# A change to a kernel

A Trainium2 kernel in raw Bass. Each change is traced through the code before it is run; then its result is given, and at the end why.

## The inputs

From the reference program:

~~~python
kernel_name = 'mk_macaron_d2_jaxref_r8_692c98'
~~~

The reference program's inputs, by name, type and shape:

~~~text
L0_attn_x: float32 [4, 1024, 128]
L0_attn_Wi: float32 [128, 128]
L0_attn_bi: float32 [128]
L0_attn_Wh: float32 [128, 128]
L0_attn_bh: float32 [128]
L0_ffn_w_up: float32 [512, 128]
L0_ffn_w_down: float32 [128, 512]
L1_attn_guidance_trajectories: float32 [64, 128]
L1_ffn_attn_mask: bool [512, 512]
L1_ffn_Wg: float32 [128, 16]
L1_ffn_Wq: float32 [16, 128, 64]
L1_ffn_bq: float32 [16, 64]
L1_ffn_Wkv: float32 [16, 128, 128]
L1_ffn_bkv: float32 [16, 128]
L1_ffn_Wo: float32 [16, 64, 128]
L1_ffn_bo: float32 [128]
L1_ffn_ln_g: float32 [128]
L1_ffn_ln_b: float32 [128]
~~~

## The kernel

This version passes the check below. Parts that the changes do not touch are left out, as marked.

~~~python
import math
from contextlib import ExitStack
import concourse.bass as bass
from concourse import mybir
fp32 = mybir.dt.float32
fp16 = mybir.dt.float16
bf16 = mybir.dt.bfloat16
ALU = mybir.AluOpType
ACT = mybir.ActivationFunctionType
P = 128
BATCH = 4
TIME = 1024
D = 128
FF = 512
BLOCKS = FF // P
STEPS = P // BATCH
TILES = TIME * BATCH // P
GUIDES = 64
WINDOW = 8
LN_EPS = 1e-5
RMS_EPS = 1e-8
MAG_EPS = 1e-6
WSUM_EPS = 1e-8
GUIDE = 0.4
HALF_MAX = 65504.0
LO = 2048.0
SHIFT_SLOT = 8
TAIL_DELAY = 6
def build(nc, x, wup_t, wdown_t, wi_t, wh_t, b_i, b_h, guides, ln_g, ln_b, ident32, ident16, diag_mask,
          window_mats, window_eps, out):
    ctx = ExitStack()
    with ctx:
        def sb(name, shape, dt=fp32):
            return ctx.enter_context(nc.sbuf_tensor(name, shape, dt))
        def bank(name, dt=fp32):
            return ctx.enter_context(nc.psum_tensor(name, [P, 512], dt))
        def sem(name):
            return ctx.enter_context(nc.semaphore(name))
        X = sb("X", [P, TILES * D])
        up_w = sb("up_w", [P, FF], fp16)
        down_w = sb("down_w", [P, BLOCKS * D], fp16)
        wh_parts = sb("wh_parts", [P, 3, P], bf16)
        wh_low = sb("wh_low", [P, P], fp16)
        wi_parts = sb("wi_parts", [P, 3, P], bf16)
        bias = sb("bias", [1, P])
# ... lines 46 to 78 left out
        guess = [sb(f"guess{i}", [P, P], fp16) for i in range(2)]
        h_lo = [sb(f"h_lo{i}", [P, P], fp16) for i in range(2)]
        h_near = [sb(f"h_near{i}", [P, P], fp16) for i in range(2)]
        xi16 = sb("xi16", [P, P], fp16)
        F = {}
# ... lines 84 to 119 left out
        Z = [bank("Z0"), bank("Z1")]
        HF = bank("HF")
        U = [bank("U0"), bank("U1")]
        ZP = bank("ZP")
        DN = bank("DN")
        TA = bank("TA")
        down_bank = {"pre": DN, "post": U[0]}
        T, A = TA[:, 0:P], TA[:, 2 * P:2 * P + D + 1]
        S = {}
# ... lines 129 to 143 left out
        z_ready, h_ready, hlo_ready = S["z"], S["h"], S["hlo"]
        near_ready, zp_ready, guess_ready = S["near"], S["zp"], S["guess"]
        block = ctx.enter_context(nc.Block())
        def after(eng, name, n):
            if isinstance(n, int) and n <= 0:
                return
            eng.wait_ge(S[name], n)
        def tile_of(t):
            return X[:, bass.ds(t * D, D)]
        def stages(r, only=None):
            if only:
                return tuple(only == s for s in ("pre", "first", "traj", "last"))
            if isinstance(r, int):
                return (r + 1 < TILES, 0 <= r - 1 < TILES, 0 <= r - 2 < TILES, 0 <= r - 3 < TILES)
            return True, True, True, True
        def after_recurrence():
            placed = [(k, TILES, "first", k) for k in range(STEPS)]
            for k in range(STEPS):
                late = TAIL_DELAY if k > SHIFT_SLOT else 0
                placed.append((k, TILES, "last", k))
                placed.append((k + late, TILES, "traj", k))
                placed.append((STEPS - 1 + TAIL_DELAY + k, TILES + 1, "last", k))
                placed.append((STEPS - 1 + late + k, TILES + 1, "traj", k))
                placed.append((2 * STEPS - 1 + TAIL_DELAY + k, TILES + 2, "last", k))
            rank = {(TILES, "first"): 0, (TILES, "last"): 1, (TILES, "traj"): 2, (TILES + 1, "last"): 3,
                    (TILES + 1, "traj"): 4, (TILES + 2, "last"): 5}
            return [(r, stage, k) for _, r, stage, k in sorted(placed, key=lambda e: (e[0], rank[e[1], e[2]]))]
        def pre_count(r):
            return min(r + 2, TILES) if isinstance(r, int) else r + 2
        @block.sync
        def _(sp):
# ... lines 175 to 215 left out
            def iteration(r, par):
                for k in range(STEPS):
                    moves(r, par, k)
            for r in range(2, TILES):
# ... lines 220 to 224 left out
        def _(pool):
# ... lines 226 to 250 left out
            def g_low(s, n, half):
                f = F[s]
                after(pool, s + f"g{half}", n)
                b = slice(2 * half, 2 * half + 2)
                nc.gpsimd.tensor_tensor(
                    f["g_parts"][:, b, 1, :], f["g"][:, half * 256:half * 256 + 256].rearrange("p (b c) -> p b c", b=2),
                    f["g_parts"][:, b, 0, :], ALU.subtract).then_inc(S[s + f"glo{half}"], 1)
            def root(dst, src, exponent, need, made, n):
                after(pool, need, n)
                nc.gpsimd.tensor_tensor(dst, src, exponent, ALU.pow).then_inc(S[made], 1)
# ... lines 261 to 310 left out
            def iteration(r, par):
                for k in range(STEPS):
                    fill(r, par, k)
            for r in range(-1, TILES):
# ... lines 315 to 318 left out
        def _(act):
            def step(r, par, k):
                cols = slice(BATCH * k, BATCH * k + BATCH)
                if r == 0 and k == 0:
                    act.wait_ge(S["xi"], 1)
                else:
                    act.wait_ge(z_ready, r * STEPS + k)
                nc.scalar.activation(HF[:, cols], Z[par][:, cols], ACT.Tanh).then_inc(h_ready, 1)
                nc.scalar.activation(h_near[par][:, cols], Z[par][:, cols], ACT.Tanh).then_inc(near_ready, 1)
            def foresee(r, par, k):
                cols = slice(BATCH * k, BATCH * k + BATCH)
                act.wait_ge(zp_ready, r * STEPS + (k + 1))
                nc.scalar.activation(guess[par][:, cols], ZP[:, cols], ACT.Tanh).then_inc(guess_ready, 1)
            def high(dst, src, need, made, n, scale=1.0):
                after(act, need, n)
                nc.scalar.activation(dst, src, ACT.Copy, scale=scale).then_inc(S[made], 1)
            def gelu_high(s, n, half):
                after(act, s + f"up{half}", n)
                nc.scalar.activation(F[s]["g_parts"][:, 2 * half:2 * half + 2, 0, :],
                                     U[half][:, 0:256].rearrange("p (b c) -> p b c", b=2), ACT.Gelu)
            def gelu_full(s, n, half):
                nc.scalar.activation(F[s]["g"][:, half * 256:half * 256 + 256], U[half][:, 0:256],
                                     ACT.Gelu).then_inc(S[s + f"g{half}"], 1)
# ... lines 342 to 381 left out
            def turn(r, par, k):
                fill(r, par, k)
                n, side = (r, par) if k + 1 < STEPS else (r + 1, 1 - par)
                if 0 <= n < TILES:
                    foresee(n, side, (k + 1) % STEPS)
                    step(n, side, (k + 1) % STEPS)
            act.wait_ge(S["ones"], 1)
            nc.scalar.activation(warm[:], ones32[:, 0:1], ACT.Gelu)
            for r in range(-1, TILES):
                for k in range(STEPS):
                    turn(r, r % 2, k)
            for r, stage, k in after_recurrence():
                fill(r, r % 2, k, stage)
        @block.vector
        def _(dve):
            def step(r, par, k):
                cols = slice(BATCH * k, BATCH * k + BATCH)
                dve.wait_ge(h_ready, r * STEPS + (k + 1))
                nc.vector.tensor_tensor(h_lo[par][:, cols], HF[:, cols], guess[par][:, cols],
                                        ALU.subtract).then_inc(hlo_ready, 1)
            def stats(dst, src, made):
                nc.vector.bn_stats(dst, src).then_inc(S[made], 1)
            def aggr(dst, src, need, made, n):
                after(dve, need, n)
                dve.sem_inc(S["passed"], 1)
                nc.vector.bn_aggr(dst, src).then_inc(S[made], 1)
            def add_eps(mv, need, made, n):
                after(dve, need, n)
                nc.vector.tensor_scalar(mv[:, 2:3], mv[:, 1:2], LN_EPS, None, ALU.add).then_inc(S[made], 1)
            def double_norm_eps(mv, need, made, n):
                after(dve, need, n)
                nc.vector.tensor_scalar(mv[:, 2:3], mv[:, 1:2], 1.0 + LN_EPS, LN_EPS * LN_EPS,
                                        ALU.mult, ALU.add).then_inc(S[made], 1)
            def normalise(dst, src, mv, scale, need, made, n):
                after(dve, need, n)
                nc.vector.tensor_scalar(dst, src, mv[:, 0:1], scale, ALU.subtract, ALU.mult).then_inc(S[made], 1)
            def low(dst, src, hi, need, made, n):
                after(dve, need, n)
                nc.vector.tensor_tensor(dst, src, hi, ALU.subtract).then_inc(S[made], 1)
            def ffn_den(s, n):
                f = F[s]
                after(dve, s + "sd", n)
                nc.vector.scalar_tensor_tensor(f["den"][:], f["sd"][:, 1:2], RMS_EPS, f["sd"][:, 0:1],
                                               ALU.mult, ALU.add).then_inc(S[s + "den"], 1)
            def ffn_scale(s, n):
                f = F[s]
                after(dve, s + "den", n)
                nc.vector.reciprocal(f["scale"][:], f["den"][:]).then_inc(S[s + "scale"], 1)
            def sum_squares(s, n):
                f = F[s]
                after(dve, s + "gram", n)
                nc.vector.scalar_tensor_tensor(f["junk"][:], down_bank[s][:, P:3 * P], 1.0, dmask[:], ALU.mult, ALU.mult,
                                               accum_out=f["ss"][:]).then_inc(S[s + "ss"], 1)
            def out_den(s, n):
                f = F[s]
                after(dve, s + "rms", n)
                nc.vector.tensor_scalar(f["rden"][:], f["rms"][:], 2.0 / math.sqrt(FF), 2.0 * RMS_EPS,
                                        ALU.mult, ALU.add).then_inc(S[s + "rden"], 1)
            def out_scale(s, n):
                f = F[s]
                after(dve, s + "rden", n)
                nc.vector.reciprocal(f["rs"][:], f["rden"][:]).then_inc(S[s + "rs"], 1)
            def ffn_out(s, n, dst, res):
                f = F[s]
                after(dve, s + "rs", n)
                nc.vector.scalar_tensor_tensor(dst, down_bank[s][:, 0:P], f["rs"][:], res, ALU.mult,
                                               ALU.add).then_inc(S[s + "y"], 1)
# ... lines 449 to 551 left out
                    nc.vector.tensor_scalar(c1[:], mwg[:], (1.0 - GUIDE) * LO, None, ALU.mult).then_inc(S["c1"], 1)
                if k == 17 and pre:
                    sum_squares("pre", n_pre)
                if k == 18 and traj:
                    low(u_lo[:], T, u_hi[:], "uhi", "ulo", n_b)
                if k == 19 and pre:
                    out_den("pre", n_pre)
                    out_scale("pre", n_pre)
                if k == 20 and pre:
                    ffn_out("pre", n_pre, x1[1 - par][:], tile_of(r + 1))
                if k == 21:
                    if pre:
                        after(dve, "prey", n_pre)
                        stats(ln_bn[:], x1[1 - par][:], "lnbn")
                    if traj:
                        after(dve, "th", n_b)
                        nc.vector.tensor_scalar(omt[:], th[:], -1.0, 1.0, ALU.mult, ALU.add).then_inc(S["omt"], 1)
                    if pre:
                        aggr(ln_mv[:, 0:2], ln_bn[:], "lnbn", "lnmv", n_pre)
                if k == 22 and pre:
                    add_eps(ln_mv, "lnmv", "lnve", n_pre)
                if k in (22, 24) and traj:
                    half = (k - 22) // 2
                    c = slice(half * P // 2, (half + 1) * P // 2)
                    after(dve, "omt", n_b)
                    nc.vector.reciprocal(rec[:, c], omt[:, c]).then_inc(S[f"rec{half}"], 1)
                if k == 23 and pre:
                    normalise(xn[:], x1[1 - par][:], ln_mv, ln_r[:], "lnr", "xn", n_pre)
                if k == 25:
                    if first:
                        sum_squares("post", n_a)
                    if pre:
                        low(xn_lo[:], T, xn_hi[:], "xnhi", "xnlo", n_pre)
                if k == 26:
                    if traj:
                        after(dve, "rec1", n_b)
                        nc.vector.scalar_tensor_tensor(ex[:], th[:], 1.0, rec[:], ALU.add,
                                                       ALU.mult).then_inc(S["ex"], 1)
                    if first:
                        out_den("post", n_a)
                if k == 27:
                    if first:
                        out_scale("post", n_a)
                    if traj:
                        low(ex_lo[:], ex[:], ex_hi[:], "exhi", "exlo", n_b)
                if k == 28:
                    if first:
                        ffn_out("post", n_a, x3[:], x2[pa][:])
                    if pre:
                        after(dve, "xi", n_pre)
                        nc.vector.tensor_scalar(xi16[:], Z[1 - par][:, 0:P], HALF_MAX, -HALF_MAX, ALU.min,
                                                ALU.max).then_inc(S["xi16"], 1)
                if k == 29:
                    if first:
                        after(dve, "posty", n_a)
                        stats(N1["bn"][:], x3[:], "n1bn")
                    if traj:
                        after(dve, "infl", n_b)
                        nc.vector.reciprocal(rsum[:], A[:, D:D + 1]).then_inc(S["rsum"], 1)
                        after(dve, "rsum", n_b)
                        nc.vector.tensor_scalar(c2[:], rsum[:], mw[:], GUIDE * LO, ALU.mult,
                                                ALU.mult).then_inc(S["c2"], 1)
                if k == 30:
                    if first:
                        aggr(N1["mv"][:, 0:2], N1["bn"][:], "n1bn", "n1mv", n_a)
                    if traj:
                        after(dve, "c2", n_b)
                        after(dve, "vn", n_b)
                        nc.vector.scalar_tensor_tensor(v[:, 0:D], A[:, 0:D], c2[:], vn[:], ALU.mult, ALU.add)
                    if first:
                        double_norm_eps(N1["mv"], "n1mv", "n1ve", n_a)
                    if traj:
                        nc.vector.tensor_scalar(v[:, D:D + 1], mw[:], LO, None, ALU.mult).then_inc(S["v"], 1)
                if k == 31:
                    if only is None and 0 <= r < TILES - 2:
                        stats(fp["bn"][:], tile_of(r + 2), "prebn")
                    if traj:
                        after(dve, "vhi", n_b)
                        nc.vector.scalar_tensor_tensor(v_lo[pb][:], v_hi[pb][:], -LO, v[:], ALU.mult,
                                                       ALU.add).then_inc(S["vlo"], 1)
            def turn(r, par, k):
                if r == -1:
                    first_tile(k)
                if r == 0:
                    prepare_guides(k)
                fill(r, par, k)
                n, side = (r, par) if k + 1 < STEPS else (r + 1, 1 - par)
                if 0 <= n < TILES:
                    step(n, side, (k + 1) % STEPS)
            def sum_weights(loaded, i):
                dve.wait_ge(S[loaded], 16)
                nc.vector.tensor_reduce(absum[:, i:i + 1], w32[:, i, :], mybir.AxisListType.X, ALU.add,
                                        apply_absolute_value=True).then_inc(S["abs"], 1)
            def ternary_weights(w, i):
                dve.wait_ge(S["thr_sum"], i + 1)
                for sign in (0, 1):
                    nc.vector.tensor_scalar(thr[:, 2 * sign + i:2 * sign + i + 1], (A, HF)[i][:, 0:1],
                                            (0.5 - sign) / (FF * D), None, ALU.mult).then_inc(S["thr"], 1)
                dve.wait_ge(S["thr"], 2 * i + 2)
                nc.vector.tensor_scalar(wtmp[:, i, :], w32[:, i, :], thr[:, 2 + i:3 + i], None,
                                        ALU.is_lt).then_inc(S["below"], 1)
                dve.wait_ge(S["below"], i + 1)
                nc.vector.scalar_tensor_tensor(w[:], w32[:, i, :], thr[:, i:i + 1], wtmp[:, i, :], ALU.is_gt,
                                               ALU.subtract).then_inc(S["tern"], 1)
            def recurrent_weights():
                dve.wait_ge(S["in_b1"], 32)
                nc.vector.tensor_tensor(bias[:], rbias1[0:1, 0, :], rbias1[0:1, 1, :], ALU.add).then_inc(S["tern"], 1)
                dve.wait_ge(S["in_r"], 32)
                nc.vector.tensor_scalar(wh_low[:], rw32[:, 1, :], HALF_MAX, -HALF_MAX, ALU.min,
                                        ALU.max).then_inc(S["tern"], 1)
                for i, w in enumerate((wi_parts, wh_parts)):
                    nc.vector.tensor_copy(w[:, 0, :], rw32[:, i, :]).then_inc(S["split"], 1)
                for i, w in enumerate((wi_parts, wh_parts)):
                    dve.wait_ge(S["split"], 1 + i)
                    nc.vector.tensor_tensor(rtmp[:, i, :], rw32[:, i, :], w[:, 0, :],
                                            ALU.subtract).then_inc(S["split"], 1)
                for i, w in enumerate((wi_parts, wh_parts)):
                    dve.wait_ge(S["split"], 3 + i)
                    nc.vector.tensor_copy(w[:, 1, :], rtmp[:, i, :]).then_inc(S["split"], 1)
                for i, w in enumerate((wi_parts, wh_parts)):
                    dve.wait_ge(S["split"], 5 + i)
                    nc.vector.tensor_tensor(w[:, 2, :], rtmp[:, i, :], w[:, 1, :], ALU.subtract).then_inc(S["tern"], 1)
            def first_tile(k):
                if k == 0:
                    dve.wait_ge(S["in_x0"], 16)
                if k == 3:
                    sum_weights("in_up", 0)
                if k == 5:
                    sum_weights("in_down", 1)
                if k == 7:
                    ternary_weights(up_w, 0)
                if k == 8:
                    ternary_weights(down_w, 1)
                if k == 9:
                    recurrent_weights()
                if k == 16:
                    dve.wait_ge(S["in_mask"], 16)
            def prepare_guides(k):
                if k == 0:
                    dve.wait_ge(S["in_x"], 64)
                    dve.wait_ge(S["in_c"], 32)
                if k == 10:
                    dve.wait_ge(S["in_g"], 16)
                    nc.vector.tensor_tensor(gwork[:], g32[:], g32[:], ALU.mult).then_inc(S["gprep"], 1)
                if k == 11:
                    dve.wait_ge(S["gprep"], 1)
                    nc.vector.reduce_sum(gsm[:, 0:1], gwork[:], mybir.AxisListType.X).then_inc(S["gprep"], 1)
                if k == 12:
                    nc.vector.reduce_max(gsm[:, 1:2], gwork[:], mybir.AxisListType.X).then_inc(S["gprep"], 1)
                if k == 13:
                    dve.wait_ge(S["in_ln"], 32)
                    nc.vector.tensor_scalar(half_g[:], half_g[:], 0.5, None, ALU.mult).then_inc(S["lnready"], 1)
                    nc.vector.tensor_scalar(half_b[:], half_b[:], 0.5, None, ALU.mult).then_inc(S["lnready"], 1)
                if k == 14:
                    dve.wait_ge(S["gpe"], 1)
                    nc.vector.reduce_max(gone[0:1, 0:1], A[0:1, 0:GUIDES], mybir.AxisListType.X).then_inc(S["gprep"], 1)
                if k == 15:
                    dve.wait_ge(S["gprep"], 4)
                    nc.vector.tensor_scalar(gone[0:1, 1:2], gone[0:1, 0:1], 1.0, None, ALU.max).then_inc(S["gprep"], 1)
                if k == 18:
                    dve.wait_ge(S["gpe"], 2)
                    nc.vector.tensor_copy(gmax2[:], A[:, 64:65]).then_inc(S["gprep"], 1)
                if k == 22:
                    dve.wait_ge(S["gps"], 2)
                    nc.vector.reciprocal(igscale[:], gscale[:]).then_inc(S["gprep"], 1)
                    nc.vector.tensor_scalar(gsm[:, 3:4], gsm[:, 2:3], RMS_EPS, None, ALU.max).then_inc(S["gprep"], 1)
                if k == 25:
                    dve.wait_ge(S["gprep"], 8)
                    nc.vector.reciprocal(gsm[:, 4:5], gsm[:, 3:4]).then_inc(S["gprep"], 1)
                    nc.vector.tensor_scalar(gval[:], g32[:], igscale[0:GUIDES, :], None,
                                            ALU.mult).then_inc(S["gprep"], 1)
                if k == 26:
                    dve.wait_ge(S["gprep"], 10)
                    nc.vector.tensor_scalar(gwork[:], g32[:], gsm[:, 4:5], None, ALU.mult).then_inc(S["gprep"], 1)
                    nc.vector.tensor_copy(guide_val[:, 0, 0:D], gval[:]).then_inc(S["gprep"], 1)
                if k == 28:
                    dve.wait_ge(S["gprep"], 12)
                    nc.vector.tensor_tensor(guide_val[:, 1, 0:D], gval[:], guide_val[:, 0, 0:D],
                                            ALU.subtract).then_inc(S["gprep"], 1)
                    nc.vector.memset(guide_val[:, 0, D:D + 1], 1.0).then_inc(S["gprep"], 1)
                    nc.vector.memset(guide_val[:, 1, D:D + 1], 0.0).then_inc(S["gprep"], 1)
                if k == 29:
                    dve.wait_ge(S["gpe"], 3)
                    nc.vector.tensor_copy(guide_hat[:, 0, :], A[:, 0:GUIDES]).then_inc(S["gprep"], 1)
                if k == 30:
                    dve.wait_ge(S["gprep"], 16)
                    nc.vector.tensor_tensor(guide_hat[:, 1, :], A[:, 0:GUIDES], guide_hat[:, 0, :],
                                            ALU.subtract).then_inc(S["gprep"], 1)
            nc.vector.memset(ones32[:], 1.0).then_inc(S["ones"], 1)
            for r in range(-1, TILES):
                for k in range(STEPS):
                    turn(r, r % 2, k)
            for r, stage, k in after_recurrence():
                fill(r, r % 2, k, stage)
        @block.tensor
        def _(pe):
            def mm(dst, stationary, moving, start, stop):
                return nc.tensor.matmul(dst, stationary, moving, start=start, stop=stop, skip_group_check=True)
            def loaded(dst, stationary, moving, start, stop):
                return nc.tensor.add_instruction(mybir.InstMatmult(
                    name=nc.get_next_instruction_name(), start_tensor_calc=start, stop_tensor_calc=stop, ldweights=False,
                    bass_skip_group_check=True, tile_size=(P, P), tile_position=(0, 0), engine=nc.tensor.engine,
                    ins=[nc.tensor.lower_ap(moving), nc.tensor.lower_ap(stationary)],
                    outs=[nc.tensor.lower_ap(dst)]))
            def before(par, k):
                end = BATCH * k if k else P
                return par if k else 1 - par, slice(end - BATCH, end)
            def input_copy(r, k):
                if r == 0:
                    pe.wait_ge(S["xi16"], 1)
                else:
                    pe.wait_ge(guess_ready, r * STEPS)
                return mm(ZP[:, 0:P], id16[:], xi16[:], True, False)
            def ahead_step(r, par, k):
                cols = slice(BATCH * k, BATCH * k + BATCH)
                side, last = before(par, k)
                pe.wait_ge(near_ready, r * STEPS + k)
                mm(ZP[:, cols], wh_low[:], h_near[side][:, last], False, True).then_inc(zp_ready, 1)
                for part in (2, 1, 0):
                    mm(Z[par][:, cols], wh_parts[:, part, :], guess[side][:, last], False, False)
            def low_step(r, par, k):
                cols = slice(BATCH * k, BATCH * k + BATCH)
                side, last = before(par, k)
                nc.tensor.ldweights(wh_low[:])
                pe.wait_ge(hlo_ready, r * STEPS + k)
                loaded(Z[par][:, cols], wh_low[:], h_lo[side][:, last], False, True).then_inc(z_ready, 1)
            def up(s, n, i):
                b, part = i // 2, i % 2
                if s == "post" and i in (0, 4):
                    after(pe, f"preg{i // 4}", min(n + 2, TILES))
                if i == 0:
                    after(pe, s + "a_lo", n)
                a = F[s]["a_lo" if part else "a_hi"]
                last = mm(U[b // 2][:, (b % 2) * P:(b % 2) * P + P], up_w[:, b * P:b * P + P], a[:], part == 0,
                          part == 1)
                if i in (3, 7):
                    last.then_inc(S[s + f"up{i // 4}"], 1)
            def down(s, n, i):
                b, part = i // 2, i % 2
                if i in (0, 4):
                    after(pe, s + f"glo{i // 4}", n)
                mm(down_bank[s][:, 0:P], F[s]["g_parts"][:, b, part, :], down_w[:, b * D:b * D + D], i == 0, i == 7)
            def gram(s, b):
                g = F[s]["g_parts"]
                last = mm(down_bank[s][:, P:3 * P], g[:, b, 0, :], g[:, b, :, :].rearrange("p a c -> p (a c)"),
                          b == 0, b == BLOCKS - 1)
                if b == BLOCKS - 1:
                    last.then_inc(S[s + "gram"], 1)
            def transpose(src, need, n, made):
                after(pe, need, n)
                nc.tensor.transpose(T, src, id32[:]).then_inc(S[made], 1)
            def biases(par):
                mm(Z[1 - par][:, 0:P], bias_rows[:], ones16[:], True, False)
            def first_biases(i):
                mm(Z[i][:, 0:P], bias[:], ones32[0:1, :], True, False)
            def input_product(n, par, i):
                if i == 0:
                    after(pe, "xnlo", n)
                w, a = [(wi_parts[:, 0, :], xn_hi[:]), (wi_parts[:, 0, :], xn_lo[:]), (wi_parts[:, 1, :], xn_hi[:]),
                        (wi_parts[:, 1, :], xn_lo[:]), (wi_parts[:, 2, :], xn_hi[:])][i]
                last = mm(Z[1 - par][:, 0:P], w, a, False, False)
                if i == 4:
                    last.then_inc(S["xi"], 1)
            def fill(r, par, k, only=None):
                pre, first, traj, last = stages(r, only)
                pa, pb, pc = 1 - par, par, 1 - par
                if k == 0 and first:
                    if r == TILES:
                        after(pe, "hlo", r * STEPS)
                    mm(DN[:, 0:P], guess[pa][:], id16[:], True, False)
                    mm(DN[:, 0:P], h_lo[pa][:], id16[:], False, True).then_inc(S["hT"], 1)
                if k == 1 and last:
                    after(pe, "vlo", r - 2)
                    whole = r == 3
                    mm(A, wmats[:, 4 if whole else 0, :], v_hi[pc][:], True, False)
                    done = mm(A, wmats[:, 5 if whole else 1, :], v_lo[pc][:], False, whole)
                    if not whole:
                        mm(A, wmats[:, 2, :], v_hi[1 - pc][:], False, False)
                        done = mm(A, wmats[:, 3, :], v_lo[1 - pc][:], False, True)
                    done.then_inc(S["win"], 1)
                if k == 3 and pre and r > 0:
                    if r == 1:
                        pe.wait_ge(S["ones16"], 1)
                        pe.wait_ge(S["biased"], 1)
                    biases(par)
                if k == 5 and pre:
                    if r == 1:
                        pe.wait_ge(S["gprep"], 17)
                    transpose(F["pre"]["xs"][:], "prexs", r + 2, "prexsT")
                if k == 7 and first:
                    if pre:
                        after(pe, "prea_lo", r + 2)
                    transpose(F["post"]["xs"][:], "postxs", r, "postxsT")
                if k == 7 and pre:
                    for i in (0, 1):
                        up("pre", r + 2, i)
                if k == 8 and pre:
                    for i in (2, 3, 4, 5):
                        up("pre", r + 2, i)
                if k == 9 and pre:
                    for i in (6, 7):
                        up("pre", r + 2, i)
                if k == 11 and first:
                    for i in range(4):
                        up("post", r, i)
                if k == 12 and pre:
                    for i in range(4):
                        down("pre", r + 2, i)
                if k == 13 and first:
                    for i in range(4, 8):
                        up("post", r, i)
                if k == 14 and pre:
                    for i in range(4, 8):
                        down("pre", r + 2, i)
                if k in (15, 16) and pre:
                    gram("pre", 2 * k - 30)
                    gram("pre", 2 * k - 29)
                if k == 17 and traj:
                    transpose(unit[:], "unit", r - 1, "unitT")
                if k == 18 and first:
                    for i in range(4):
                        down("post", r, i)
                if k == 19 and traj:
                    after(pe, "ulo", r - 1)
                    mm(A[0:GUIDES, 0:P], guide_hat[:, 0, :], u_hi[:], True, False)
                    mm(A[0:GUIDES, 0:P], guide_hat[:, 0, :], u_lo[:], False, False)
                    mm(A[0:GUIDES, 0:P], guide_hat[:, 1, :], u_hi[:], False, True).then_inc(S["dots"], 1)
                if r == -1 and k == 19:
                    pe.wait_ge(S["tern"], 6)
                    first_biases(0)
                    first_biases(1)
                if k in (22, 23) and first:
                    gram("post", 2 * k - 44)
                    gram("post", 2 * k - 43)
                if k == 21 and first:
                    for i in range(4, 8):
                        down("post", r, i)
                if k == 24 and pre:
                    if r == 0:
                        pe.wait_ge(S["gprep"], 6)
                    transpose(xn[:], "xn", r + 2, "xnT")
                if k == 26 and pre:
                    for i in range(4):
                        input_product(r + 2, par, i)
                if k == 27 and pre:
                    input_product(r + 2, par, 4)
                if k == 28 and traj:
                    after(pe, "exlo", r - 1)
                    mm(A, ex_hi[:], guide_val[:, 0, :], True, False)
                    mm(A, ex_hi[:], guide_val[:, 1, :], False, False)
                    mm(A, ex_lo[:], guide_val[:, 0, :], False, True).then_inc(S["infl"], 1)
                if r == -1 and k in (4, 5):
                    i = k - 4
                    pe.wait_ge(S["ones"], 1)
                    pe.wait_ge(S["abs"], i + 1)
                    mm((A, HF)[i][:, 0:1], ones32[:], absum[:, i:i + 1], True, True).then_inc(S["thr_sum"], 1)
                if r == -1 and k == 5:
                    pe.wait_ge(S["tern"], 1)
                if r == -1 and k == 9:
                    pe.wait_ge(S["tern"], 2)
                if r == 0 and k == 13:
                    pe.wait_ge(S["gprep"], 3)
                    nc.tensor.transpose(A[0:1, 0:GUIDES], gsm[:, 1:2], id32[0:GUIDES, 0:GUIDES]).then_inc(S["gpe"], 1)
                if r == 0 and k == 16:
                    pe.wait_ge(S["gprep"], 5)
                    mm(A[:, 64:65], ones32[0:1, :], gone[0:1, 1:2], True, True).then_inc(S["gpe"], 1)
                if r == 0 and k == 27:
                    pe.wait_ge(S["gprep"], 11)
                    pe.wait_ge(S["xnlo"], 2)
                    nc.tensor.transpose(A[:, 0:GUIDES], gwork[:], id32[0:GUIDES, 0:GUIDES]).then_inc(S["gpe"], 1)
            def turn(r, par, k):
                opening = r == 0 and k == 0
                if opening:
                    pe.wait_ge(S["in_i16"], 16)
                    input_copy(r, k).then_inc(zp_ready, 1)
                elif k == 0 and not (r == -1):
                    input_copy(r, k)
                if r == 1 and k == 0:
                    pe.wait_ge(S["in_c"], 32)
                if not opening and not (r == -1):
                    ahead_step(r, par, k)
                    low_step(r, par, k)
                if k:
                    fill(r, par, k - 1)
            pe.wait_ge(S["in_id"], 16)
            for r in range(-1, TILES):
                for k in range(STEPS):
                    turn(r, r % 2, k)
            for r, stage, k in after_recurrence():
                fill(r, r % 2, k, stage)
def window_constants():
    import numpy as np
    mats = np.zeros((P, 6, P), np.float32)
    eps = np.zeros((P, 2), np.float32)
    for to in range(STEPS):
        for k in range(WINDOW):
            t = to - (WINDOW - 1) + k
            for b in range(BATCH):
                if t >= 0:
                    mats[t * BATCH + b, 0, to * BATCH + b] = WINDOW - 1 + 9 * k
                else:
                    mats[(t + STEPS) * BATCH + b, 2, to * BATCH + b] = WINDOW - 1 + 9 * k
        w = min(to, WINDOW)
        unit = 10 * max(w - 1, 1)
        for j in range(w):
            t = to - w + 1 + j
            for b in range(BATCH):
                mats[t * BATCH + b, 4, to * BATCH + b] = (w - 1) + 9 * j if w > 1 else 1
        eps[to * BATCH:(to + 1) * BATCH, 0] = 10 * (WINDOW - 1) * WSUM_EPS
        eps[to * BATCH:(to + 1) * BATCH, 1] = unit * WSUM_EPS
    for i in (1, 3, 5):
        mats[:, i, :] = mats[:, i - 1, :] / LO
    return mats.astype(np.float16), eps
def kernel(**inputs):
    import numpy as np
    import concourse.bacc as bacc
    from concourse.bass_utils import run_bass_kernel_spmd
    x = np.asarray(inputs["L0_attn_x"])
    tokens = np.ascontiguousarray(np.transpose(x, (1, 0, 2))).reshape(TIME * BATCH, D)
    mats, eps = window_constants()
    eye = np.eye(P, dtype=np.float32)
    arrays = {
        "x": tokens,
        "w_up_t": np.ascontiguousarray(np.asarray(inputs["L0_ffn_w_up"]).T),
# ... lines 976 to 988 left out
    }
    nc = bacc.Bacc("TRN2", target_bir_lowering=False, num_devices=1)
    args = [nc.dram_tensor(n, a.shape, mybir.dt.from_np(a.dtype), kind="ExternalInput").ap() for n, a in arrays.items()]
    out = nc.dram_tensor("result", (TIME * BATCH, D), fp32, kind="ExternalOutput").ap()
# ... lines 993 to 997 left out
~~~

## The check

Each version is built for the chip and then run in the instruction-level simulator with its race detector on. The run must end, and the outputs must be finite and agree with the reference within bounds. A version can fail by a data race, a semaphore race, a deadlock, NaN or inf, wrong values, a read of memory that it has not written, or a refusal by the build. The simulator fills memory that was never written with NaN and refuses most reads of bytes that still belong to an earlier tile. The race detector takes semaphore waits and drains, with what follows from them, as order. Queue order serves between TensorE's matmuls and transposes, except in the row-tile case below; on another engine it does not order a compute instruction's write after an earlier compute instruction's read, whatever the distance. It also counts as data races, when nothing orders them, two engines on one PSUM bank and 32-partition quadrant, reads included; two matmuls from different row tiles of one tiling mode into one bank and quadrant; and two Pool instructions in which different Q7 cores both read or both write the same 16 partitions, the cores being counted from each operand's start partition. A wait on an engine's compute instruction covers its earlier compute instructions. Most reads of SBUF or PSUM bytes last written under another tensor's name are refused, padding included.

## Change 1, to the kernel above

~~~diff
--- before.py
+++ after.py
@@ -749,9 +749,9 @@
                 return nc.tensor.matmul(dst, stationary, moving, start=start, stop=stop, skip_group_check=True)
             def loaded(dst, stationary, moving, start, stop):
                 return nc.tensor.add_instruction(mybir.InstMatmult(
-                    name=nc.get_next_instruction_name(), start_tensor_calc=start, stop_tensor_calc=stop, ldweights=False,
-                    bass_skip_group_check=True, tile_size=(P, P), tile_position=(0, 0), engine=nc.tensor.engine,
-                    ins=[nc.tensor.lower_ap(moving), nc.tensor.lower_ap(stationary)],
+                    name=nc.get_next_instruction_name(), start_tensor_calc=start, stop_tensor_calc=stop,
+                    ldweights=False, bass_skip_group_check=True, tile_size=(P, P), tile_position=(0, 0),
+                    engine=nc.tensor.engine, ins=[nc.tensor.lower_ap(moving), nc.tensor.lower_ap(stationary)],
                     outs=[nc.tensor.lower_ap(dst)]))
             def before(par, k):
                 end = BATCH * k if k else P
@@ -765,14 +765,15 @@
             def ahead_step(r, par, k):
                 cols = slice(BATCH * k, BATCH * k + BATCH)
                 side, last = before(par, k)
-                pe.wait_ge(near_ready, r * STEPS + k)
-                mm(ZP[:, cols], wh_low[:], h_near[side][:, last], False, True).then_inc(zp_ready, 1)
+                pe.wait_ge(guess_ready, r * STEPS + k)
                 for part in (2, 1, 0):
                     mm(Z[par][:, cols], wh_parts[:, part, :], guess[side][:, last], False, False)
+                nc.tensor.ldweights(wh_low[:])
+                pe.wait_ge(near_ready, r * STEPS + k)
+                loaded(ZP[:, cols], wh_low[:], h_near[side][:, last], False, True).then_inc(zp_ready, 1)
             def low_step(r, par, k):
                 cols = slice(BATCH * k, BATCH * k + BATCH)
                 side, last = before(par, k)
-                nc.tensor.ldweights(wh_low[:])
                 pe.wait_ge(hlo_ready, r * STEPS + k)
                 loaded(Z[par][:, cols], wh_low[:], h_lo[side][:, last], False, True).then_inc(z_ready, 1)
             def up(s, n, i):
~~~

### Trace

1. The diff, hunk by hunk.
 - Hunk 1 re-wraps the arguments of `loaded`; keywords and operands are unchanged.
 - Hunk 2, `ahead_step`: the leading wait becomes `guess_ready >= r*STEPS+k`. The three `Z[par]` matmuls now come first. Then follow `ldweights(wh_low)`, the `near_ready` wait and the `ZP` product, now through `loaded`.
 - Hunk 2, `low_step`: loses its own `ldweights`. Touched are banks Z0, Z1 and ZP and semaphores guess, near, zp, z and hlo.

2. Are the counts right? ACT runs `foresee(0,0)` in turn (-1,31), so `guess_ready` is r*32+k+1 after `foesee` of (r,k), meaning `foresee(r,k)`. `near_ready` is also r*32+k+1 after `step(r,k)`.
 - PE at (0,1) waits guess >= 1, which is `foresee(0,0)`, needing zp >= 1 from the opening `input_copy`.
 - At (5,16) it waits 176, which is `foresee(5,15)`.
 - At (31,31) it waits 1023, which is `foresee(31,30)`.
 The guess columns read, `guess[side][:, last]`, are exactly those written by that foresee, so this read-after-write closes.

3. Could the new order deadlock? At (r,k) PE waits for `foresee(r,k-1)`, which needs zp >= r*32+k, made by PE in its previous `ahead_step`. The near wait needs `step(r,k-1)`, which needs z >= r*32+k-1, made by `low_step(r,k-1)`. Both producers stand earlier in the PE queue. For (0,1), `step(0,0)` waits on `S["xi"]` >= 1, whose product PE issued in an earlier fill. No cycle appears in these lines.

4. Do the stationary weights survive to `low_step`? Between `ldweights(wh_low)` and the second `loaded` stand only the near wait, the ZP product, the hlo wait and the Z product. `turn` calls `ahead_step` and `low_step` back to back, and `fill` comes after both. Per the Trainium skill's TensorE page, weights may stay for several matmuls, and MATMULs stay in program order. `wh_low` and the moving operands `h_near` and `h_lo` are all fp16 [P, ...]. This closes.

5. Accumulation: ZP is opened by `input_copy` with start True over 128 columns; the later ZP product adds with start False, as it did. The Z products keep their order 2, 1, 0, then low. The sums are unchanged.

6. What did the removed leading wait also protect? `near_ready >= r*32+k` meant that `step(r,k-1)` had finished both activations, each reading `Z[par][:, cols]`. The new leading wait covers only `foresee(r,k-1)`, which stands before `step(r,k-1)` in the ACT queue:
 `act.wait_ge(zp_ready, ...)`, guess; then `act.wait_ge(z_ready, ...)`, `activation(HF..., Z[par]...)`, `activation(h_near..., Z[par]...)`.
 Is anything else ordering those reads before the Z matmuls of (r,k)?

7. Trip (0,1). PE waits guess >= 1, then writes `Z[0][:, 4:8]`. ACT, having finished `foresee(0,0)`, runs `step(0,0)`, reading `Z[0][:, 0:4]` on 128 partitions. `Z0` is [P, 512] fp32, one whole 2 KiB bank, so the columns differ but bank and quadrants are the same. In turn (0,0) PE runs the opening copy and skips `fill` because k is 0. Turn (0,1) begins directly with `ahead_step`. Nothing printed makes PE wait for the two Tanh reads before it writes; the near wait stands after the three writes.

8. A middle trip, (5,16): `step(5,15)` is released by z >= 175 from `low_step(5,15)` and reads `Z[1]` columns 60:64. PE goes through `fill(5,1,14)`, then waits guess 176 and writes columns 64:68 of `Z[1]`. That fill's waits for gelu and similar results concern ACT work queued before this step, so they do not cover it.
 At k = 0 the side changes: `step(r-1,31)` reads `Z[1-par]` while PE writes `Z[par]`, so that trip has no such clash. The last trip (31,31) clashes like the middle one.

9. Is a read against a matmul write at other columns harmless? The Trainium skill's PSUM page says that two engines on one bank and quadrant collide even on disjoint columns, and that guarding goes by bank and quadrant. The check counts it as a data race. The suspicion stands.

10. The rest, briefly. The `ZP` write follows near, hence `foresee(r,k-1)`'s read of ZP. `h_lo` still has its hlo wait. `guess` overwrites keep their earlier consumers' order through zp, incremented after the three guess matmuls. The omitted lines of `fill` on ACT cannot put an order between this step and the PE queue that PE does not wait for.

11. Correction to step 2: the word "foesee" there means `foresee`; the counts stand.

12. Forecast: the unordered pair, PE writes of `Z[par]` against the ACT Tanh reads of the preceding step, is present from (0,1) on and in 31 of 32 steps of each tile. No value fault or hang precedes it. A PSUM bank data race is expected.

Verdict before the run: it fails with a data race (chance of passing: 4 in 100).

### Result

The version failed with a data race.

~~~text
PsumBankConflict: PSUM bank conflict (core 0): PE WRITE(Z0) and the earlier Activation READ(Z0) both use PSUM bank 0, partitions 0-31, and nothing orders them: the earlier instruction is Activation instruction #10 and engine PE is only synchronized with Activation instructions through #8.
Prior Instruction I-1496 : ACT Activation out=[dt.float16@h_near0_set:[[128, 128], [1, 4]]] in=[dt.float32@Z0_set:[[512, 128], [1, 4]], 0, 1, 0] func=ActivationFunctionType.Tanh  update:S[near]++1
Current Instruction I-14055 :  PE Matmult wait:S[guess]>=1 out=[dt.float32@Z0_set+4:[[512, 128], [1, 4]]] in=[dt.float16@guess0_set:[[128, 128], [1, 4]], dt.bfloat16@wh_parts_set+256:[[384, 128], [1, 128]]] start_tensor_calc=False stop_tensor_calc=False tile_size=(128, 128) tile_position=(0, 0) 
Prior Instruction Traceback:
  File 
~~~

## Trying a fix

Steps 6 and 7 found it: the prior instruction, I-1496, Activation #10, is the `h_near` Tanh reading Z0; PE's `wait:S[guess]>=1` on I-14055 covers Activation only through #8. The leading wait must again be `near_ready`; the order and shared `ldweights` stay.

~~~diff
--- before.py
+++ after.py
@@ -766,9 +766,8 @@
                 cols = slice(BATCH * k, BATCH * k + BATCH)
                 side, last = before(par, k)
-                pe.wait_ge(guess_ready, r * STEPS + k)
+                pe.wait_ge(near_ready, r * STEPS + k)
                 for part in (2, 1, 0):
                     mm(Z[par][:, cols], wh_parts[:, part, :], guess[side][:, last], False, False)
                 nc.tensor.ldweights(wh_low[:])
-                pe.wait_ge(near_ready, r * STEPS + k)
                 loaded(ZP[:, cols], wh_low[:], h_near[side][:, last], False, True).then_inc(zp_ready, 1)
             def low_step(r, par, k):
~~~

`near_ready >= r*STEPS+k` puts both Tanh reads of the preceding step, and the earlier `foresee`, before the three `Z[par]` writes and the `ZP` write. Its producer needs only the previous `low_step`, so no cycle arises. The remaining risk is the single `ldweights` serving two `loaded` products, a path the first run may have stopped short of; nothing loads other weights between them, so a pass is likely. Chance of passing: 91 in 100.

The patched version passed the check.

The pass confirms that the `near_ready` wait closes the race and that one `ldweights` can serve both products in the simulator; the patched version was not run on a chip. It cures the fault and keeps the new order. Given up is the overlap of the `Z[par]` matmuls with the preceding Tanhs, also at k = 0, where the bank changes and `guess_ready` would order the `Z[par]` writes.

"must again be `near_ready`" is too strong: `guess_ready` could stay the leading wait if the `near_ready` wait came next, before the three matmuls and the `ldweights`. "needs only the previous `low_step`" is false: `foresee` stands earlier in ACT's queue and waits on `zp_ready`, and `step(0,0)` waits on `S["xi"]`. PE issues these producers earlier. ACT's left-out `fill` lines stand in the same queue and were not traced; that no cycle arises through them is shown by the pass.

## Why change 1 failed

The deciding rule comes from the Trainium skill's PSUM page and the message: two engines must not use one bank and quadrant when nothing orders them, even at different columns. Before the change the leading `near_ready` wait protected these lines, since its increment comes from the second Tanh and also covers the first.

On a chip, overlap would raise `PSUM_COLLISION` and mostly give the reader wrong data. Whether this pair overlaps there is not run.

The trace in hindsight. Steps 6 and 7 decided it, and the message confirms their pair, columns, bank and `guess >= 1`. Recounted, 176, 1023 and 175 hold, and step 11 repairs the name misspelled in step 2.

The failing result shows only the (0,1) case. The claim of "31 of 32 steps of each tile" in step 12, and step 8's remark that the fill's waits concern earlier ACT work, rest partly on ACT's left-out `fill` lines and are not shown one by one. The result settles the doubt raised in step 9 for the check. The pass of the patched version bears out step 4, that the weights survive to `low_step`, in the simulator.

To carry over. When a wait is exchanged for another, list every read and write that the old wait also covered, and find what else orders each. For PSUM accesses by two engines, compare the bank and quadrant rather than the columns.
